# Earlier early-chunk sort schedule, interleaved table-split prologue on TensorE and ScalarE, and a two-part load of the source indices

A Trainium2 kernel in raw Bass, reviewed for correctness before it was run.

## The reference

~~~python
import numpy as np
import jax
import jax.numpy as jnp
def _softmax(x, axis=-1):
    return jax.nn.softmax(x, axis=axis)
def _gelu(x):
    return jax.nn.gelu(x, approximate=True)
def _silu(x):
    return jax.nn.silu(x)
def _sigmoid(x):
    return jax.nn.sigmoid(x)
def _layernorm(x, axis=-1, eps=1e-05):
    m = jnp.mean(x, axis=axis, keepdims=True)
    v = jnp.var(x, axis=axis, keepdims=True)
    return (x - m) / jnp.sqrt(v + eps)
def _scatter_add(tgt, idx, src, axis=0):
    return tgt.at[idx].add(src)
def _segment_sum(src, seg, n):
    return jax.ops.segment_sum(src, seg, n)
kernel_name = 'mk_gnn_resnorm_d1_gnn_r32_e8a216'
def setup_inputs(seed: int=0):
    np.random.seed(seed)
    _w = jnp.asarray
    def _rec_inputs():
        import jax
        import jax.numpy as jnp
        _gk = jax.random.key(seed)
        x = -0.0005121 + 1.001 * jax.random.normal(jax.random.fold_in(_gk, 1), (3125, 64), jnp.float32)
        _s = jax.random.randint(jax.random.fold_in(_gk, 2), (25000,), 0, 3125, jnp.int32)
        _d = jax.random.randint(jax.random.fold_in(_gk, 3), (25000,), 0, 3125, jnp.int32)
        _loop = jnp.arange(3125, dtype=jnp.int32)
        src = jnp.concatenate([_s, _d, _loop])
        dst = jnp.concatenate([_d, _s, _loop])
        _o = jnp.argsort(dst, stable=True)
        src = src[_o]
        dst = dst[_o]
        edge_weight1 = jax.random.uniform(jax.random.fold_in(_gk, 12), (53125, 1), jnp.float32, 0.0, 0.999999)
        return (x, src, dst, edge_weight1)
    x, src, dst, edge_weight1 = _rec_inputs()
    def _L0_gnn_setup():
        import jax, jax.numpy as jnp
        import numpy as np
        N_NODES = 50000
        N_EDGES = 25000
        NODE_NF = 64
        HIDDEN_NF = 128
        def _linear_params(key, fan_in, fan_out):
            kw, kb = jax.random.split(key)
            bound = 1.0 / np.sqrt(fan_in)
            W = jax.random.uniform(kw, (fan_in, fan_out), minval=-bound, maxval=bound, dtype=jnp.float32)
            b = jax.random.uniform(kb, (fan_out,), minval=-bound, maxval=bound, dtype=jnp.float32)
            return (W, b)
        key = jax.random.key(seed)
        ks = jax.random.split(key, 8)
        h = jax.random.normal(ks[0], (N_NODES, NODE_NF), dtype=jnp.float32)
        row = jax.random.randint(ks[1], (N_EDGES,), 0, N_NODES)
        col = jax.random.randint(ks[2], (N_EDGES,), 0, N_NODES)
        dist = jax.random.uniform(ks[3], (N_EDGES, 1), dtype=jnp.float32)
        eW1, eb1 = _linear_params(ks[4], 2 * NODE_NF + 1, HIDDEN_NF)
        eW2, eb2 = _linear_params(ks[5], HIDDEN_NF, HIDDEN_NF)
        nW1, nb1 = _linear_params(ks[6], HIDDEN_NF + NODE_NF, HIDDEN_NF)
        nW2, nb2 = _linear_params(ks[7], HIDDEN_NF, NODE_NF)
        return {'h': h, 'row': row, 'col': col, 'dist': dist, 'eW1': eW1, 'eb1': eb1, 'eW2': eW2, 'eb2': eb2, 'nW1': nW1, 'nb1': nb1, 'nW2': nW2, 'nb2': nb2}
    _L0_gnn_all = _L0_gnn_setup()
    _L0_gnn_in = {k: v for k, v in _L0_gnn_all.items() if k in ('eW1', 'eb1', 'eW2', 'eb2', 'nW1', 'nb1', 'nW2', 'nb2')}
    del _L0_gnn_all
    return {'x': x, 'src': src, 'dst': dst, 'edge_weight1': edge_weight1, 'L0_gnn_eW1': _L0_gnn_in['eW1'], 'L0_gnn_eb1': _L0_gnn_in['eb1'], 'L0_gnn_eW2': _L0_gnn_in['eW2'], 'L0_gnn_eb2': _L0_gnn_in['eb2'], 'L0_gnn_nW1': _L0_gnn_in['nW1'], 'L0_gnn_nb1': _L0_gnn_in['nb1'], 'L0_gnn_nW2': _L0_gnn_in['nW2'], 'L0_gnn_nb2': _L0_gnn_in['nb2']}
def reference(x, src, dst, edge_weight1, L0_gnn_eW1, L0_gnn_eb1, L0_gnn_eW2, L0_gnn_eb2, L0_gnn_nW1, L0_gnn_nb1, L0_gnn_nW2, L0_gnn_nb2):
    import jax
    import jax.numpy as jnp
    def _L0_gnn_ref(h, row, col, dist, eW1, eb1, eW2, eb2, nW1, nb1, nW2, nb2):
        import jax, jax.numpy as jnp
        import numpy as np
        N_NODES = 50000
        N_EDGES = 25000
        NODE_NF = 64
        HIDDEN_NF = 128
        def _linear_params(key, fan_in, fan_out):
            kw, kb = jax.random.split(key)
            bound = 1.0 / np.sqrt(fan_in)
            W = jax.random.uniform(kw, (fan_in, fan_out), minval=-bound, maxval=bound, dtype=jnp.float32)
            b = jax.random.uniform(kb, (fan_out,), minval=-bound, maxval=bound, dtype=jnp.float32)
            return (W, b)
        edge_in = jnp.concatenate([h[row], h[col], dist], axis=1)
        e = jax.nn.silu(edge_in @ eW1 + eb1)
        e = jax.nn.silu(e @ eW2 + eb2)
        agg = jax.ops.segment_sum(e, row, num_segments=h.shape[0])
        node_in = jnp.concatenate([h, agg], axis=1)
        out = jax.nn.silu(node_in @ nW1 + nb1) @ nW2 + nb2
        return out
    x = _layernorm(x + _L0_gnn_ref(x, src, dst, edge_weight1, L0_gnn_eW1, L0_gnn_eb1, L0_gnn_eW2, L0_gnn_eb2, L0_gnn_nW1, L0_gnn_nb1, L0_gnn_nW2, L0_gnn_nb2), axis=-1)
    return x
_drawn_inputs = setup_inputs
def setup_inputs(seed=0):
    import zlib
    import numpy as np
    out = dict(_drawn_inputs(seed))
    spreads = {}
    factors = {'edge_weight1': 39.441, 'L0_gnn_nb1': 4.257}
    for name, (base, spread) in spreads.items():
        noise = np.random.default_rng([zlib.crc32(name.encode()), seed]).standard_normal(out[name].shape)
        drawn = base * np.exp(spread * noise) if base else spread * noise
        out[name] = jnp.asarray(drawn.astype(out[name].dtype))
    for name, factor in factors.items():
        out[name] = (out[name] * factor).astype(out[name].dtype)
    return out
~~~

## The kernel before

This version passed the check below.

Parts that the change does not touch are left out, as marked.

~~~python
from contextlib import ExitStack
import concourse.bass as bass
from concourse import mybir
F32 = mybir.dt.float32
BF16 = mybir.dt.bfloat16
I32 = mybir.dt.int32
ALU = mybir.AluOpType
ACT = mybir.ActivationFunctionType
AX = mybir.AxisListType
ENG = mybir.EngineType
NODES, NF, HID = 3125, 64, 128
EDGES = 53125
LO = 125
WIN = NODES // LO
EP = 125
ECOL = EDGES // EP
SLOT = 128
GT = 4
SPLITS = 3
EPS = 1e-5
ROUND = 1.5 * 2.0 ** 23
LOAD = [50, 30, 40, 46, 52, 52, 52, 52, 51]
CHUNKS = len(LOAD)
COL0 = [sum(LOAD[:k]) for k in range(CHUNKS)]
EVEN = [n + n % 2 for n in LOAD]
LEFT = WIN * (SLOT - 1)
# ... lines 27 to 29 left out
FULL = [full_tiles(k) for k in range(CHUNKS)]
COLS = [n + WIN for n in FULL]
SURE = [-(-(EP * sum(LOAD[:k + 1]) - LEFT) // SLOT) for k in range(CHUNKS)]
FLUSH = EDGES // SLOT
TILES = FLUSH + WIN
GROUPS = TILES // GT
TABLE = 512
CMAX, NMAX, BATCH = max(COLS), max(EVEN), 6
V = 4
HALF = WIN // 2 + 1
WSPLIT = [(0, HALF), (HALF, WIN)]
RING = 6
ENC = 8192
TAG = 1 << 29
assert sum(LOAD) == ECOL and TILES % GT == 0 and all(n % 2 == 0 for n in LOAD[:-1]) and V * CMAX <= 512
assert all(EP * COL0[k] // SLOT + FULL[k] <= TABLE for k in range(CHUNKS)) and EP * max(LOAD) + SLOT <= 8000
def chunk_of(g):
    for k in range(CHUNKS):
        if GT * (g + 1) <= SURE[k]:
            return k
    return CHUNKS - 1
def batches(k):
    return [(a, min(BATCH, LOAD[k] - a)) for a in range(0, LOAD[k], BATCH)]
MATCH, SCAN, TOTAL, OFFSET, SUM, SLOTS, DEST, WINDOW, SORT, READ, CARRY, CLOSE, ENCODE, NODE_X, RESIDUAL = (
    "match", "scan", "total", "offset", "sum", "slots", "dest", "window", "sort", "read", "carry", "close", "encode",
    "node_x", "residual")
VECTOR, TENSOR = {}, {}
def at(table, step, *parts):
    table.setdefault(step, []).extend(parts)
def sorts(k, *steps):
    for i, s in enumerate(steps):
        at(VECTOR, s, (SORT, k, i))
        at(TENSOR, s, (SORT, k, i))
    assert len(steps) == len(batches(k))
def plan():
    at(TENSOR, 0, (CARRY, 1, 0))
    sorts(1, 1, 1, 1, 2, 2)
    at(TENSOR, 2, (CLOSE, 1, 0))
    at(VECTOR, 3, (READ, 1, 0), (ENCODE, 2, 0), (MATCH, 2, 0), (SCAN, 2, 0), (SCAN, 2, 1), (TOTAL, 2, 0))
    at(TENSOR, 6, (CARRY, 2, 0))
    at(TENSOR, 5, (OFFSET, 2, 0))
    at(VECTOR, 5, (OFFSET, 2, 0), (SUM, 2, 0))
    at(TENSOR, 6, (DEST, 2, 0))
    at(VECTOR, 6, (SUM, 2, 1), (SLOTS, 2, 0))
    at(VECTOR, 7, (DEST, 2, 0))
    at(TENSOR, 7, (WINDOW, 2, 0))
    at(VECTOR, 8, (WINDOW, 2, 0))
    sorts(2, 8, 8, 8, 9, 9, 10, 10)
    at(TENSOR, 10, (CLOSE, 2, 0))
    at(VECTOR, 10, (ENCODE, 3, 0), (MATCH, 3, 0))
    at(VECTOR, 11, (READ, 2, 0), (SCAN, 3, 0), (SCAN, 3, 1), (TOTAL, 3, 0))
    at(TENSOR, 12, (OFFSET, 3, 0))
    at(VECTOR, 12, (ENCODE, 4, 0))
    at(VECTOR, 13, (OFFSET, 3, 0), (SUM, 3, 0))
    at(TENSOR, 13, (CARRY, 3, 0))
    at(TENSOR, 14, (DEST, 3, 0))
    at(VECTOR, 14, (SUM, 3, 1), (SLOTS, 3, 0), (DEST, 3, 0))
    at(TENSOR, 14, (WINDOW, 3, 0))
    at(VECTOR, 15, (WINDOW, 3, 0))
    sorts(3, 15, 15, 16, 16, 17, 17, 18, 18)
    at(TENSOR, 18, (CLOSE, 3, 0))
    at(VECTOR, 19, (READ, 3, 0))
    for k in range(4, CHUNKS):
        a = 17 + 12 * (k - 4)
        at(VECTOR, a - 2, (MATCH, k, 0))
        at(VECTOR, a - 1, (SCAN, k, 0))
        at(VECTOR, a, (SCAN, k, 1), (TOTAL, k, 0))
        at(TENSOR, a, (OFFSET, k, 0))
        at(VECTOR, a + 2, (OFFSET, k, 0))
        at(TENSOR, a + 2, (DEST, k, 0))
        at(VECTOR, a + 3, (SUM, k, 0))
        at(VECTOR, a + 4, (DEST, k, 0))
        at(TENSOR, a + 4, (WINDOW, k, 0))
        at(VECTOR, a + 5, (SUM, k, 1))
        at(TENSOR, a + 6, (CARRY, k, 0))
        at(VECTOR, a + 6, (WINDOW, k, 0), (SLOTS, k, 0))
        steps = [23, 23, 24, 25, 25, 26, 27, 27, 28] if k == 4 else list(range(a + 6, a + 6 + len(batches(k))))
        sorts(k, *steps)
        last = steps[-1]
        at(TENSOR, last, (CLOSE, k, 0))
        at(VECTOR, last + 2, (READ, k, 0))
    for n in range(6):
        at(TENSOR, 84 + 2 * n, (NODE_X, n, 0))
    for i in range(4):
        at(VECTOR, 85 + 2 * i, (RESIDUAL, 0, i))
plan()
assert all((READ, k, 0) in sum((VECTOR.get(s, []) for s in range(SURE[k - 1] // GT - 1)), []) for k in range(1, CHUNKS))
CODED = {0: (0, COL0[1]), 1: (COL0[1], COL0[2]), 2: (COL0[2], COL0[3]), 3: (COL0[3], COL0[4]), 4: (COL0[4], ECOL)}
CODED_STEP = {4: 2, 12: 3, 14: 4}
CARRY_AT = {s: k for s, parts in TENSOR.items() for name, k, i in parts if name == CARRY}
BAT0 = [sum(len(batches(j)) for j in range(k)) for k in range(CHUNKS)]
FLUSH_GROUP = FLUSH // GT
SPANS = [(max(0, GT * n - FLUSH % GT), GT * n + GT - FLUSH % GT) for n in range(TILES // GT - FLUSH_GROUP)]
assert SPANS[-1][1] == WIN
PAIRS = [(b, min(b + 2, WIN)) for b in range(0, WIN, 2)]
PAIR_SPANS = [(a, min(a + 4, len(PAIRS))) for a in range(0, len(PAIRS), 4)]
PARTS = [(s, b, min(b + 4, WIN)) for s in range(1, SPLITS) for b in range(0, WIN, 4)]
USE_PQ = len(PAIR_SPANS)
USE_PARTS = USE_PQ + len(PAIRS)
USES = USE_PARTS + len(PARTS)
def part_use(s, b1):
    if s == 0:
        return USE_PQ + (b1 + 1) // 2 - 1
    return USE_PARTS + PARTS.index((s, (b1 - 1) // 4 * 4, b1))
OUT_SPANS = [(0, SPANS[1][1])] + SPANS[2:]
OUTS = len(OUT_SPANS)
LAST_SPLIT = [(0, 13), (13, 21), (21, WIN)]
ACT_SQUARES = (0, 1, 3)
ROWS = [(0, 112), (112, LO)]
def build(nc, x, src, dst, edge_weight, eW1, eb1, eW2, eb2, nW1, nb1, nW2, nb2, out):
    with ExitStack() as ctx:
        def sb(name, shape, dt=F32):
            return ctx.enter_context(nc.sbuf_tensor(name, shape, dt))
        def ps(name, shape, dt=F32):
            return ctx.enter_context(nc.psum_tensor(name, shape, dt))
        def sem(name):
            return ctx.enter_context(nc.semaphore(name))
        q_table = nc.dram_tensor("q_table", [NODES, HID], F32).ap()
# ... lines 148 to 240 left out
        flat_ps = [t[:].rearrange("p v c -> p (v c)") for t in sort_ps]
        earlier_ps = [t[0:EP, 0:WIN] for t in flat_ps]
        all_ps = [t[0:EP, 32:32 + WIN] for t in flat_ps]
        dest_ps = [t[0:V * WIN, 64:65] for t in flat_ps]
        upto_ps = [t[0:WIN, 66:67] for t in flat_ps]
        window_ps = [t[0:1, 128:256] for t in flat_ps]
        pre_ps = [ps(f"pre_ps{i}", [128, 512]) for i in range(2)]
        e_ps = [ps(f"e_ps{i}", [128, 512]) for i in range(2)]
        seg_ps = ps("seg_ps", [128, 512])
        y_banks = [e_ps[1], turn_ps, pre_ps[0], e_ps[0], turn_ps, pre_ps[0]]
        hid_banks = [flat_ps[0], flat_ps[1]] * 3 + [pre_ps[1]]
        work_ps = [pre_ps[0], pre_ps[1], e_ps[0], e_ps[1]]
        names = ("src_in dst_in w_landed x_in w1_in b2_in_sem w2_in nodes_in iotas_ready fills_ready zeros_ready "
                 "v_done ident_ready consts_ready agg_clear work_ready work_read wc_in "
                 "b2_ps_ready b2_copied q_stored enc_ready load_ready "
                 "totals_ready offsets_ready dest_ready dests_ready upto_ready window_ready window_read rest_ready restT_ready "
                 "to_ready hots_ready sort_mm sorted_ready index_ready sort_read w_split w_full w_parted "
                 "hot_ready w_placed hotT_ps_ready hotT_ready hot32_ready pre_ready h1_ready e_ready e2_ready seg_ready "
                 "agg_added agg_whole hx_ps_ready hx_ready x_centred hid_ps_ready hid_summed hid_ready y_ready y_read ln_var ln_squares ln_sd ln_done out_stored").split()
        (src_in, dst_in, w_landed, x_in, w1_in, b2_in_sem, w2_in, nodes_in, iotas_ready, fills_ready, zeros_ready,
         v_done, ident_ready, consts_ready, agg_clear, work_ready, work_read, wc_in,
         b2_ps_ready, b2_copied, q_stored, enc_ready, load_ready,
         totals_ready, offsets_ready, dest_ready, dests_ready, upto_ready, window_ready, window_read, rest_ready, restT_ready,
         to_ready, hots_ready, sort_mm, sorted_ready, index_ready, sort_read, w_split, w_full, w_parted,
         hot_ready, w_placed, hotT_ps_ready, hotT_ready, hot32_ready, pre_ready, h1_ready, e_ready, e2_ready, seg_ready,
         agg_added, agg_whole, hx_ps_ready, hx_ready, x_centred, hid_ps_ready, hid_summed, hid_ready, y_ready, y_read, ln_var, ln_squares, ln_sd, ln_done, out_stored) = (
            sem(n) for n in names)
        rows_in = [sem(f"rows_in{i}") for i in range(RING)]
        HOTS = 1 + V
        FILLS = 7
        def table(t, t0, n, width):
            flat = t[:].rearrange("p t e -> p (t e)")
            at = slice(t0 * width, (t0 + n) * width) if isinstance(t0, int) else bass.ds(t0 * width, n * width)
            return flat[:, at].rearrange("p (t e) -> p t e", e=width)
        def windows_of(t, n):
            b0, b1 = SPANS[n]
            return t[:, 0:(b1 - b0) * LO].rearrange("p (b l) -> p b l", b=b1 - b0)
        block = ctx.enter_context(nc.Block())
        @block.sync
        def _(sp):
            for a, b in ROWS:
                sp.dma_start(src_i[a:b, :], src.rearrange("(p t) -> p t", p=EP)[a:b, :]).then_inc(src_in, 16)
            for a, b in ROWS:
                sp.dma_start(w_in[a:b, :], edge_weight.rearrange("(p t) o -> p (t o)", p=EP)[a:b, :]).then_inc(w_landed, 16)
            for a, b in ROWS:
                sp.dma_start(dst_i[a:b, :], dst.rearrange("(p t) -> p t", p=EP)[a:b, :]).then_inc(dst_in, 16)
            sp.dma_start(eb1_sb[:], eb1.rearrange("(f a) -> f a", a=1)).then_inc(w2_in, 16)
            sp.dma_start(bw_in[:, 0, :], eb2.rearrange("(a f) -> a f", a=1)).then_inc(b2_in_sem, 16)
            sp.dma_start(bw_in[:, 1, :], eW1[2 * NF:2 * NF + 1, :]).then_inc(b2_in_sem, 16)
            sp.dma_start(w2_sb[:], eW2).then_inc(w2_in, 16)
            for e in range(2):
                sp.dma_start(n1x_sb[NF * e:NF * e + NF, e, :], nW1[0:NF, :]).then_inc(nodes_in, 16)
            sp.dma_start(n1a_sb[:], nW1[NF:NF + HID, :]).then_inc(nodes_in, 16)
            sp.dma_start(nb1_sb[:], nb1.rearrange("(f a) -> f a", a=1)).then_inc(nodes_in, 16)
            sp.dma_start(n2_sb[:], nW2).then_inc(nodes_in, 16)
            sp.dma_start(nb2_sb[:], nb2.rearrange("(a f) -> a f", a=1).to_broadcast([LO, NF])).then_inc(nodes_in, 16)
            q_rows_out = q_table.rearrange("(p b) f -> p b f", b=WIN)
            for n0, n1 in ((0, 7), (7, len(PAIRS))):
                sp.wait_ge(work_read, USE_PQ + n1)
                b0, b1 = PAIRS[n0][0], PAIRS[n1 - 1][1]
                for a, b in ROWS:
                    sp.dma_start(q_rows_out[a:b, b0:b1, :], q_sb[a:b, b0:b1, :]).then_inc(q_stored, 16)
            sp.wait_ge(b2_copied, SPLITS)
            sp.dma_start(p_table[LO:128].rearrange("p b s f -> p b (s f)"),
                         bw_part[:, 1].rearrange("p s f -> p (s f)").unsqueeze(1).to_broadcast([SPLITS, WIN, SPLITS * HID])) \
                .then_inc(wc_in, 16)
            for i, (b0, b1) in enumerate(LAST_SPLIT):
                sp.wait_ge(ln_done, i + 1)
                for a, b in ROWS:
                    sp.dma_start(out.rearrange("(p b) f -> p b f", b=WIN)[a:b, b0:b1, :],
                                 yc[a:b, b0:b1, :]).then_inc(out_stored, 16)
            sp.wait_ge(out_stored, 32 * len(LAST_SPLIT))
        @block.scalar
        def _(act):
            A = nc.scalar
            for a, b in ROWS:
                act.dma_start(x_sb[a:b, :], x.rearrange("(p b) f -> p (b f)", b=WIN)[a:b, :]).then_inc(x_in, 16)
            for e in range(2):
                act.dma_start(w1_sb[NF * e:NF * e + NF, :, e, :],
                              eW1[0:2 * NF, :].rearrange("(q p) f -> p q f", q=2)).then_inc(w1_in, 16)
            def clear(t):
                A.activation(t[:], ones[:, 0:1].to_broadcast([HID, NODES]), ACT.Copy, scale=0.0).then_inc(agg_clear, 1)
            act.wait_ge(fills_ready, 1)
            clear(agg[0])
            def twice(values):
# ... lines 326 to 328 left out
            def load_twice(v, a, b):
                t = w_in if v == 0 else enc_i[:, v - 1, :]
                A.activation(load[:, a:b, v, :], twice(high(t, a, b)), ACT.Copy).then_inc(load_ready, 1)
            def load_coded(k):
                act.wait_ge(enc_ready, k + 1)
                for v in range(1, V):
                    load_twice(v, *CODED[k])
            def split_weights(k):
# ... lines 337 to 343 left out
                for s in range(SPLITS):
                    if s == 1:
                        act.wait_ge(w_split, k + 1)
                    for t0, size, cols in where:
                        if cols.start:
                            last.then_inc(w_full, 1)
                            act.wait_ge(w_full, s + 1)
                        last = A.activation(table(w_parts, t0, size, SPLITS)[:, :, s], parts[s][:, cols], ACT.Copy)
                    if s == 0 and k < CHUNKS - 1:
                        A.activation(rest[:], bank[:, :, n:n + WIN], ACT.Copy).then_inc(rest_ready, 1)
                last.then_inc(w_parted, 1)
            def starts(k):
                return nc.values_load_multi_w_load_instructions(
                    queue_i[0:1, k:k + 1], engines=(ENG.Activation,), min_val=0, max_val=EP * COL0[k] // SLOT,
                    skip_runtime_bounds_check_because="no more full tiles than edges / 128")[1][0]
            for n, (q0, q1) in enumerate(PAIR_SPANS):
                act.wait_ge(work_ready, n + 1)
                r = 2 * NF if 2 * q1 <= WIN else NF
                A.activation(xT[0:r, q0:q1, :],
                             work_ps[n % 4][0:r, 0:(q1 - q0) * LO].rearrange("p (b l) -> p b l", b=q1 - q0),
                             ACT.Copy).then_inc(work_read, 1)
            for q, (b0, b1) in enumerate(PAIRS):
                n = b1 - b0
                act.wait_ge(work_ready, USE_PQ + q + 1)
                both = work_ps[(USE_PQ + q) % 4][0:LO, 0:2 * n * HID].rearrange("p (q b f) -> p q b f", q=2, b=n)
                A.activation(p_table[0:LO, b0:b1, 0, :], both[:, 0], ACT.Copy)
                A.activation(q_sb[:, b0:b1, :], both[:, 1], ACT.Copy).then_inc(work_read, 1)
                if q == 2:
                    act.wait_ge(w_landed, 32)
                    load_twice(0, 0, ECOL)
                if q == 6:
                    load_coded(0)
            for s in range(SPLITS):
                act.wait_ge(b2_ps_ready, s + 1)
                A.activation(bw_part[:, :, s, :], seg_ps[0:SPLITS, 0:2 * HID].rearrange("p (a f) -> p a f", a=2), ACT.Copy).then_inc(b2_copied, 1)
            act.wait_ge(b2_ps_ready, SPLITS + 1)
            A.activation(b2_rows[:], seg_ps[0:SPLITS, 2 * HID:3 * HID].unsqueeze(1).to_broadcast([SPLITS, GT, HID]),
                         ACT.Copy).then_inc(b2_copied, 1)
            clear(agg[1])
            for i, (s, b0, b1) in enumerate(PARTS):
                act.wait_ge(work_ready, USE_PARTS + i + 1)
                A.activation(p_table[0:LO, b0:b1, s, :],
                             work_ps[(USE_PARTS + i) % 4][0:LO, 0:(b1 - b0) * HID].rearrange("p (b f) -> p b f", b=b1 - b0),
                             ACT.Copy).then_inc(work_read, 1)
                if i == 8:
                    split_weights(0)
            act.wait_ge(w2_in, 32)
            def place_weights(g):
                act.wait_ge(hot_ready, g + 1)
                if g == 0 or chunk_of(g) != chunk_of(g - 1):
                    act.wait_ge(w_parted, chunk_of(g) + 1)
                A.activation(hot[:, g % 3, :, LO:128], w_parts[:, GT * g:GT * g + GT, :], ACT.Copy).then_inc(w_placed, 1)
            def convert(g):
                if g >= 4:
                    act.wait_ge(seg_ready, g - 3)
                A.activation(hot32[:, g % 4], hot[:, g % 3, :, 0:LO], ACT.Copy).then_inc(hot32_ready, 1)
            def turned(g):
                act.wait_ge(hotT_ps_ready, g + 1)
                if g >= 2:
                    act.wait_ge(pre_ready, g - 1)
                if g in CARRY_AT:
                    A.activation(restT[:], restT_ps, ACT.Copy).then_inc(restT_ready, 1)
                A.activation(hotT[:, g % 2, :], hotT_ps, ACT.Copy).then_inc(hotT_ready, 1)
            def silu1(m):
                act.wait_ge(pre_ready, m + 1)
# ... lines 409 to 416 left out
            def node_x(n):
                b0, b1 = SPANS[n]
                act.wait_ge(hx_ps_ready, n + 1)
                act.wait_ge(q_stored, 64)
                A.activation(hx[:, b0 * LO:b1 * LO], hid_banks[n][:, 0:(b1 - b0) * LO], ACT.Copy).then_inc(hx_ready, 1)
            def hidden(n):
                b0, b1 = SPANS[n]
                if n == 0:
                    act.wait_ge(nodes_in, 96)
                if n < 6:
                    act.wait_ge(hid_summed, n + 1)
                    before_silu = hid_sb[:, n % 2, :]
                else:
                    act.wait_ge(hid_ps_ready, n + 1)
                    before_silu = hid_banks[n]
                if n >= 5:
                    act.wait_ge(y_ready, n - 4)
                A.activation(hT[:, n % 4, 0:(b1 - b0) * LO] if n else hT_first[:], before_silu[:, 0:(b1 - b0) * LO], ACT.Silu,
                             bias=nb1_sb[:, 0:1]).then_inc(hid_ready, 1)
            def squares(i):
                act.wait_ge(y_read, i + 1)
                for b in range(*OUT_SPANS[i]):
                    summed = sum(OUT_SPANS[j][1] - OUT_SPANS[j][0] for j in ACT_SQUARES if j < i) + b - OUT_SPANS[i][0]
                    act.wait_ge(ln_var, summed)
                    A.activation(square[:], yc[:, b, :], ACT.Square, accum_out=stat[:, 1, b:b + 1]).then_inc(ln_var, 1)
            def deviation(i):
                b0, b1 = LAST_SPLIT[i]
                act.wait_ge(ln_var, sum(OUT_SPANS[j][1] - OUT_SPANS[j][0] for j in ACT_SQUARES if OUT_SPANS[j][1] <= b1))
                act.wait_ge(ln_squares, sum(1 for j in range(OUTS) if j not in ACT_SQUARES and OUT_SPANS[j][1] <= b1))
                A.activation(stat[:, 2, b0:b1], stat[:, 1, b0:b1], ACT.Sqrt, bias=eps_sb[:, 0:1],
                             scale=1.0 / NF).then_inc(ln_sd, 1)
            place_weights(0)
            turned(0)
            convert(0)
            load_coded(1)
            for m in range(GROUPS):
                if m >= 1:
                    silu2(m - 1)
                for name, k, i in VECTOR.get(m - 1, ()):
                    if name == READ:
                        split_weights(k)
                if m + 1 < GROUPS:
                    place_weights(m + 1)
                silu1(m)
                if m + 1 < GROUPS:
                    turned(m + 1)
                    convert(m + 1)
                if m in CODED_STEP:
                    load_coded(CODED_STEP[m])
                for name, n, i in TENSOR.get(m, ()):
                    if name == NODE_X:
                        node_x(n)
# ... lines 469 to 478 left out
            hidden(6)
            act.wait_ge(fills_ready, FILLS)
            deviation(0)
            squares(3)
# ... lines 483 to 485 left out
        def _(pool):
            P = nc.gpsimd
            P.iota(part_i[:], pattern=[[0, 1]], base=0, channel_multiplier=1).then_inc(iotas_ready, 1)
            P.iota(iota_i[:], pattern=[[1, 512]], base=0, channel_multiplier=0).then_inc(iotas_ready, 1)
            P.iota(dest_i[:], pattern=[[128, V], [1, WIN]], base=0, channel_multiplier=0).then_inc(iotas_ready, 1)
            fills = [(ones[:], 1.0), (ones3[:], 1.0), (run_prev[:], 0.0), (carried[:], 0.0), (win_b[:, ECOL:ECOL + 1], -1.0),
                     (queue_f[:], 0.0), (eps_sb[:], EPS)]
            zeros = [(w1_sb[NF:2 * NF, :, 0, :], 0.0), (w1_sb[0:NF, :, 1, :], 0.0), (xT[NF:2 * NF, len(PAIRS) - 1, :], 0.0),
                     (n1x_sb[NF:2 * NF, 0, :], 0.0), (n1x_sb[0:NF, 1, :], 0.0)]
            P.memset(fills[0][0], 1.0).then_inc(fills_ready, 1)
            pool.wait_ge(fills_ready, 1)
            for n, (t, value) in enumerate(zeros):
                pool.wait_ge(zeros_ready, n)
                P.memset(t, value).then_inc(zeros_ready, 1)
            pool.wait_ge(zeros_ready, len(zeros))
            for n, (t, value) in enumerate(fills):
                if n:
                    pool.wait_ge(fills_ready, n)
                    P.memset(t, value).then_inc(fills_ready, 1)
            pool.wait_ge(q_stored, 64)
            for g in range(GROUPS):
# ... lines 507 to 516 left out
        def _(pe):
            def mm(o, lhsT, rhs, start, stop, **kw):
                return nc.tensor.matmul(o, lhsT, rhs, start=start, stop=stop, **kw)
            def sort(k, i):
                c, n = COLS[k], BAT0[k] + i
                a, m = batches(k)[i]
# ... lines 523 to 528 left out
                last.then_inc(sort_mm, 1)
            def part(name, k, i):
                if name == OFFSET:
                    pe.wait_ge(totals_ready, k + 1)
# ... lines 533 to 549 left out
                elif name == NODE_X:
                    node_x(k)
            pe.wait_ge(x_in, 32)
            pe.wait_ge(ident_ready, 1)
            for n, (q0, q1) in enumerate(PAIR_SPANS):
                for q in range(q0, q1):
                    b0, b1 = PAIRS[q]
                    last = nc.tensor.transpose(work_ps[n % 4][0:(b1 - b0) * NF, (q - q0) * LO:(q - q0 + 1) * LO],
                                               x_sb[:, b0 * NF:b1 * NF], ident_f[0:LO, 0:LO])
                last.then_inc(work_ready, 1)
            pe.wait_ge(w1_in, 32)
            pe.wait_ge(zeros_ready, 3)
            for q, (b0, b1) in enumerate(PAIRS):
                n = b1 - b0
                pe.wait_ge(work_read, max(q // 4, USE_PQ + q - 4) + 1)
                mm(work_ps[(USE_PQ + q) % 4][0:LO, 0:2 * n * HID].rearrange("p (q b f) -> p q b f", q=2, b=n),
                   xT[0:n * NF, q, :], w1_sb[0:n * NF, :, 0:n, :], True, True).then_inc(work_ready, 1)
                if q == 3:
                    pe.wait_ge(consts_ready, 1)
                    pe.wait_ge(fills_ready, FILLS)
                    part(OFFSET, 0, 0)
                if q == 8:
                    part(DEST, 0, 0)
            def p_part(i):
                s, b0, b1 = PARTS[i]
                u = USE_PARTS + i
                o = work_ps[u % 4][0:LO, 0:(b1 - b0) * HID]
                pe.wait_ge(work_read, max(u - 4, part_use(s - 1, b1)) + 1)
                for b in range(b0, b1, 2):
                    n = min(2, b1 - b)
                    mm(o[:, (b - b0) * HID:(b - b0 + n) * HID], xT[0:n * NF, b // 2, :],
                       w1_sb[0:n * NF, 0, 0:n, :].rearrange("p b f -> p (b f)"), b == b0, False)
                for t in range(s):
                    last = mm(o, minus_b[0:LO, 0:LO], p_table[0:LO, b0:b1, t, :], False, t == s - 1)
                last.then_inc(work_ready, 1)
            parts = iter(range(len(PARTS)))
            def p_parts(n):
                for _ in range(n):
                    p_part(next(parts))
            pe.wait_ge(b2_in_sem, 32)
            for s in range(SPLITS):
                if s:
                    pe.wait_ge(b2_copied, s)
                last = mm(seg_ps[0:SPLITS, 0:2 * HID], ones[0:1, 0:SPLITS], bw_in[:].rearrange("p a f -> p (a f)"), True, s == 0)
                for t in range(s):
                    last = mm(seg_ps[0:SPLITS, 0:2 * HID], minus_b[0:SPLITS, 0:SPLITS], bw_part[:, :, t, :], False, t == s - 1)
                last.then_inc(b2_ps_ready, 1)
            pe.wait_ge(b2_copied, SPLITS)
            for s in range(SPLITS):
                last = mm(seg_ps[0:SPLITS, 2 * HID:3 * HID], pick_b[:, SPLITS * s:SPLITS * (s + 1)], bw_part[:, 0, s, :],
                          s == 0, s == SPLITS - 1)
            last.then_inc(b2_ps_ready, 1)
            part(WINDOW, 0, 0)
            p_parts(3)
            for i in range(len(batches(0))):
                sort(0, i)
                if i in (3, 6):
                    p_parts(1)
            def turn(g):
                pe.wait_ge(w_placed, g + 1)
                if g >= 1:
                    pe.wait_ge(hotT_ready, g)
                for j in range(GT):
                    last = nc.tensor.transpose(hotT_ps[:, j * 128:(j + 1) * 128], hot[:, g % 3, j, :], ident_b[:])
                if g in CARRY_AT:
                    pe.wait_ge(rest_ready, CARRY_AT[g])
                    last = nc.tensor.transpose(restT_ps, rest[:].rearrange("p v b -> p (v b)"), ident_b[:])
                last.then_inc(hotT_ps_ready, 1)
            p_flat = p_table[:].rearrange("p b s f -> p (b s f)")
            def first_layer(m):
                if m == 0 or chunk_of(m) != chunk_of(m - 1):
                    pe.wait_ge(w_split, chunk_of(m) + 1)
                windows = nc.values_load_multi_w_load_instructions(
                    p_at[0:1, GT * m:GT * m + GT], engines=(ENG.PE,), min_val=0, max_val=(WIN - 1) * SPLITS * HID,
                    skip_runtime_bounds_check_because="a window's number is a count of 24 comparisons")[1]
                pe.wait_ge(rows_in[m % RING], 16 * GT * (m // RING + 1))
# ... lines 626 to 628 left out
                for j in range(GT):
                    o = pre_ps[m % 2][:, j * 128:(j + 1) * 128]
                    mm(o, q_rows[:, m % RING, j, :], ident_f[:], True, False, is_transpose=True)
                    for s in range(SPLITS):
                        last = mm(o, p_flat[:, bass.ds(windows[j] + s * HID, HID)],
                                  hotT[:, m % 2, j * 128:(j + 1) * 128], False, s == SPLITS - 1)
# ... lines 635 to 662 left out
            def node_x(n):
                pe.wait_ge(w_parted, CHUNKS)
                pe.wait_ge(nodes_in, 96)
                pe.wait_ge(zeros_ready, 5)
                if n >= 2:
                    pe.wait_ge(hx_ready, n - 1)
# ... lines 669 to 679 left out
            def node_out(i):
                b0, b1 = OUT_SPANS[i]
                n = i + 1
                pe.wait_ge(hid_ready, n + 1)
                if i == 0:
                    pe.wait_ge(x_centred, 1)
                if i >= 4:
                    pe.wait_ge(y_read, i - 2)
                for b in range(b0, b1):
                    at = b - SPANS[n][0]
                    h = hT_first[:] if at < 0 else hT[:, n % 4, at * LO:(at + 1) * LO]
                    last = mm(y_banks[i][0:LO, (b - b0) * NF:(b - b0 + 1) * NF], h, n2_sb[:], True, True)
                last.then_inc(y_ready, 1)
            p_parts(3)
            part(OFFSET, 1, 0)
            p_parts(2)
            part(DEST, 1, 0)
            p_parts(4)
            part(WINDOW, 1, 0)
            pe.wait_ge(work_read, USES)
            pe.wait_ge(wc_in, 16)
            pe.wait_ge(b2_copied, SPLITS + 1)
            pe.wait_ge(w2_in, 32)
            turn(0)
            for m in range(GROUPS):
                first_layer(m)
                if m >= 1:
                    segment(m - 1)
                if m + 1 < GROUPS:
                    turn(m + 1)
                for name, k, i in TENSOR.get(m, ()):
                    if name != CARRY:
                        part(name, k, i)
                if m == GROUPS - 1:
                    pe.wait_ge(y_read, 1)
# ... lines 715 to 730 left out
        def _(dve):
            D = nc.vector
# ... lines 733 to 739 left out
            def then(ins):
                done(mark(ins))
            dve.wait_ge(iotas_ready, 3)
            mark(D.tensor_copy(part_f[:], part_i[:]))
            then(D.tensor_copy(iota_f[:], iota_i[:]))
# ... lines 745 to 769 left out
            added, picked, scanned = {}, {}, {}
            def part(name, k, i):
                if name == RESIDUAL:
                    residual(i)
# ... lines 774 to 868 left out
            def residual(i):
                wide = [LO, WIN, NF]
                if i == 0:
                    dve.wait_ge(nodes_in, 96)
                    then(D.tensor_tensor(yc, yc, nb2_sb[:].unsqueeze(1).to_broadcast(wide), ALU.add))
                    then(D.tensor_reduce(n2_sum[:], n2_sb[:], AX.X, ALU.add))
# ... lines 875 to 889 left out
            def pairs(ap):
                return ap.rearrange("p v (a b) -> p v a b", b=2)
            def sort(k, i):
                c, n = COLS[k], BAT0[k] + i
                a, m = batches(k)[i]
# ... lines 895 to 908 left out
                for v in range(V):
                    D.tensor_tensor(pairs(load_hot[:, q, 0:m, v, 0:c]), pairs(col_hot[:, q, 0:m, 0:c]),
                                    each(load[:, c0:c0 + m, v, :], c), ALU.mult).then_inc(hots_ready, 1)
            def read_sorted(k):
                n, c = FULL[k], COLS[k]
# ... lines 914 to 920 left out
                if k == 0:
                    dve.wait_ge(sort_mm, len(batches(0)))
                else:
                    dve.wait_ge(sorted_ready, k)
# ... lines 925 to 956 left out
            def add_segments(m):
                if m <= FLUSH_GROUP:
# ... lines 959 to 962 left out
                    for j in range(GT):
                        if m * GT + j >= 2:
                            dve.wait_ge(agg_added, m * GT + j - 1)
                        o = agg[j % 2][:, bass.ds(windows[j], LO)]
                        D.tensor_tensor(o, o, seg_ps[:, j * LO:(j + 1) * LO], ALU.add).then_inc(agg_added, 1)
                else:
                    dve.wait_ge(agg_whole, m - FLUSH_GROUP + 1)
                    dve.wait_ge(seg_ready, m + 1)
                    for j in range(GT):
                        o = agg[0][:, (GT * m + j - FLUSH) * LO:(GT * m + j - FLUSH + 1) * LO]
                        D.tensor_tensor(o, o, seg_ps[:, j * LO:(j + 1) * LO], ALU.add).then_inc(agg_added, 1)
            def merge(n):
                b0, b1 = SPANS[n]
# ... lines 976 to 1001 left out
            def scale(i):
# ... lines 1003 to 1005 left out
                D.tensor_tensor(yc[:, b0:b1, :], yc[:, b0:b1, :],
                                stat[:, 0, b0:b1].unsqueeze(2).to_broadcast([LO, b1 - b0, NF]), ALU.mult).then_inc(ln_done, 1)
            dve.wait_ge(fills_ready, FILLS)
            dve.wait_ge(src_in, 32)
            nodes(*CODED[0])
            for name, i in ((MATCH, 0), (SCAN, 0), (SCAN, 1), (TOTAL, 0)):
                part(name, 0, i)
            dve.wait_ge(w_landed, 32)
            dve.wait_ge(dst_in, 32)
            encode(*CODED[0])
            for name, i in ((OFFSET, 0), (SUM, 0), (SUM, 1), (DEST, 0), (SLOTS, 0), (SORT, 0), (SORT, 1), (WINDOW, 0)):
                part(name, 0, i)
            for i in range(2, len(batches(0))):
                sort(0, i)
            read_sorted(0)
            one_hots(0)
            for name, i in ((ENCODE, 0), (MATCH, 0), (SCAN, 0), (SCAN, 1), (TOTAL, 0), (OFFSET, 0), (SUM, 0), (DEST, 0), (SUM, 1),
                            (SLOTS, 0), (WINDOW, 0)):
                part(name, 1, i)
            dve.wait_ge(agg_clear, 2)
            for m in range(GROUPS):
                if m >= 2:
                    add_segments(m - 2)
                if m + 1 < GROUPS:
                    one_hots(m + 1)
                for name, k, i in VECTOR.get(m, ()):
                    part(name, k, i)
                n = m - FLUSH_GROUP - 2
                if n == 0:
# ... lines 1035 to 1053 left out
_INS = ["x", "src", "dst", "edge_weight1", "L0_gnn_eW1", "L0_gnn_eb1", "L0_gnn_eW2", "L0_gnn_eb2",
        "L0_gnn_nW1", "L0_gnn_nb1", "L0_gnn_nW2", "L0_gnn_nb2"]
def kernel(**inputs):
# ... lines 1057 to 1062 left out
    for name in _INS:
        a = _np.ascontiguousarray(inputs[name])
        arrays[f"in_{name}_dram"] = a
        args.append(nc.dram_tensor(f"in_{name}_dram", a.shape, _mybir.dt.from_np(a.dtype), kind="ExternalInput").ap())
    args.append(nc.dram_tensor("out_0_dram", (NODES, NF), _mybir.dt.float32, kind="ExternalOutput").ap())
# ... lines 1068 to 1071 left out
~~~

## The change

The change shortens the prologue and brings the sorting of the first chunks forward. Only the source-index columns of chunk 0 are loaded first, and the remainder follows behind the weights and destinations under its own semaphore. TensorE and ScalarE fill the latency of the three-way bias split with table-split parts and the first sort batch. The code words of chunk 1 are prepared earlier in ScalarE's prologue, sorts of chunk 1 start one step sooner and those of chunks 2 and 3 several steps sooner, and all later chunks move two steps earlier.

~~~diff
--- before.py
+++ after.py
@@ -62,36 +62,33 @@
         at(TENSOR, s, (SORT, k, i))
     assert len(steps) == len(batches(k))
 def plan():
     at(TENSOR, 0, (CARRY, 1, 0))
-    sorts(1, 1, 1, 1, 2, 2)
-    at(TENSOR, 2, (CLOSE, 1, 0))
-    at(VECTOR, 3, (READ, 1, 0), (ENCODE, 2, 0), (MATCH, 2, 0), (SCAN, 2, 0), (SCAN, 2, 1), (TOTAL, 2, 0))
-    at(TENSOR, 6, (CARRY, 2, 0))
-    at(TENSOR, 5, (OFFSET, 2, 0))
-    at(VECTOR, 5, (OFFSET, 2, 0), (SUM, 2, 0))
-    at(TENSOR, 6, (DEST, 2, 0))
-    at(VECTOR, 6, (SUM, 2, 1), (SLOTS, 2, 0))
-    at(VECTOR, 7, (DEST, 2, 0))
-    at(TENSOR, 7, (WINDOW, 2, 0))
-    at(VECTOR, 8, (WINDOW, 2, 0))
-    sorts(2, 8, 8, 8, 9, 9, 10, 10)
-    at(TENSOR, 10, (CLOSE, 2, 0))
-    at(VECTOR, 10, (ENCODE, 3, 0), (MATCH, 3, 0))
-    at(VECTOR, 11, (READ, 2, 0), (SCAN, 3, 0), (SCAN, 3, 1), (TOTAL, 3, 0))
-    at(TENSOR, 12, (OFFSET, 3, 0))
-    at(VECTOR, 12, (ENCODE, 4, 0))
-    at(VECTOR, 13, (OFFSET, 3, 0), (SUM, 3, 0))
-    at(TENSOR, 13, (CARRY, 3, 0))
-    at(TENSOR, 14, (DEST, 3, 0))
-    at(VECTOR, 14, (SUM, 3, 1), (SLOTS, 3, 0), (DEST, 3, 0))
-    at(TENSOR, 14, (WINDOW, 3, 0))
-    at(VECTOR, 15, (WINDOW, 3, 0))
-    sorts(3, 15, 15, 16, 16, 17, 17, 18, 18)
-    at(TENSOR, 18, (CLOSE, 3, 0))
-    at(VECTOR, 19, (READ, 3, 0))
+    sorts(1, 0, 0, 1, 1, 1)
+    at(TENSOR, 1, (CLOSE, 1, 0))
+    at(VECTOR, 2, (READ, 1, 0), (ENCODE, 2, 0), (MATCH, 2, 0), (SCAN, 2, 0), (SCAN, 2, 1), (TOTAL, 2, 0))
+    at(TENSOR, 2, (OFFSET, 2, 0))
+    at(VECTOR, 3, (OFFSET, 2, 0), (SUM, 2, 0), (SUM, 2, 1))
+    at(TENSOR, 3, (DEST, 2, 0))
+    at(VECTOR, 4, (DEST, 2, 0), (SLOTS, 2, 0))
+    at(TENSOR, 4, (WINDOW, 2, 0))
+    at(TENSOR, 5, (CARRY, 2, 0))
+    sorts(2, 4, 4, 5, 5, 6, 6, 6)
+    at(VECTOR, 4, (WINDOW, 2, 0))
+    at(TENSOR, 6, (CLOSE, 2, 0))
+    at(VECTOR, 7, (READ, 2, 0), (ENCODE, 3, 0), (MATCH, 3, 0), (SCAN, 3, 0), (SCAN, 3, 1), (TOTAL, 3, 0))
+    at(TENSOR, 7, (OFFSET, 3, 0))
+    at(VECTOR, 8, (OFFSET, 3, 0), (SUM, 3, 0), (SUM, 3, 1))
+    at(TENSOR, 8, (DEST, 3, 0))
+    at(VECTOR, 9, (DEST, 3, 0), (SLOTS, 3, 0), (ENCODE, 4, 0))
+    at(TENSOR, 9, (WINDOW, 3, 0))
+    at(TENSOR, 10, (CARRY, 3, 0))
+    sorts(3, 10, 10, 11, 11, 12, 12, 13, 13)
+    at(VECTOR, 10, (WINDOW, 3, 0))
+    at(TENSOR, 13, (CLOSE, 3, 0))
+    at(VECTOR, 14, (READ, 3, 0))
     for k in range(4, CHUNKS):
-        a = 17 + 12 * (k - 4)
+        a = 15 + 12 * (k - 4)
         at(VECTOR, a - 2, (MATCH, k, 0))
         at(VECTOR, a - 1, (SCAN, k, 0))
         at(VECTOR, a, (SCAN, k, 1), (TOTAL, k, 0))
         at(TENSOR, a, (OFFSET, k, 0))
@@ -102,9 +99,9 @@
         at(TENSOR, a + 4, (WINDOW, k, 0))
         at(VECTOR, a + 5, (SUM, k, 1))
         at(TENSOR, a + 6, (CARRY, k, 0))
         at(VECTOR, a + 6, (WINDOW, k, 0), (SLOTS, k, 0))
-        steps = [23, 23, 24, 25, 25, 26, 27, 27, 28] if k == 4 else list(range(a + 6, a + 6 + len(batches(k))))
+        steps = [21, 21, 22, 23, 23, 24, 25, 25, 26] if k == 4 else list(range(a + 6, a + 6 + len(batches(k))))
         sorts(k, *steps)
         last = steps[-1]
         at(TENSOR, last, (CLOSE, k, 0))
         at(VECTOR, last + 2, (READ, k, 0))
@@ -114,9 +111,9 @@
         at(VECTOR, 85 + 2 * i, (RESIDUAL, 0, i))
 plan()
 assert all((READ, k, 0) in sum((VECTOR.get(s, []) for s in range(SURE[k - 1] // GT - 1)), []) for k in range(1, CHUNKS))
 CODED = {0: (0, COL0[1]), 1: (COL0[1], COL0[2]), 2: (COL0[2], COL0[3]), 3: (COL0[3], COL0[4]), 4: (COL0[4], ECOL)}
-CODED_STEP = {4: 2, 12: 3, 14: 4}
+CODED_STEP = {3: 2, 8: 3, 10: 4}
 CARRY_AT = {s: k for s, parts in TENSOR.items() for name, k, i in parts if name == CARRY}
 BAT0 = [sum(len(batches(j)) for j in range(k)) for k in range(CHUNKS)]
 FLUSH_GROUP = FLUSH // GT
 SPANS = [(max(0, GT * n - FLUSH % GT), GT * n + GT - FLUSH % GT) for n in range(TILES // GT - FLUSH_GROUP)]
@@ -249,16 +246,16 @@
         seg_ps = ps("seg_ps", [128, 512])
         y_banks = [e_ps[1], turn_ps, pre_ps[0], e_ps[0], turn_ps, pre_ps[0]]
         hid_banks = [flat_ps[0], flat_ps[1]] * 3 + [pre_ps[1]]
         work_ps = [pre_ps[0], pre_ps[1], e_ps[0], e_ps[1]]
-        names = ("src_in dst_in w_landed x_in w1_in b2_in_sem w2_in nodes_in iotas_ready fills_ready zeros_ready "
+        names = ("src_in src_rest_in dst_in w_landed x_in w1_in b2_in_sem w2_in nodes_in iotas_ready fills_ready zeros_ready "
                  "v_done ident_ready consts_ready agg_clear work_ready work_read wc_in "
                  "b2_ps_ready b2_copied q_stored enc_ready load_ready "
                  "totals_ready offsets_ready dest_ready dests_ready upto_ready window_ready window_read rest_ready restT_ready "
                  "to_ready hots_ready sort_mm sorted_ready index_ready sort_read w_split w_full w_parted "
                  "hot_ready w_placed hotT_ps_ready hotT_ready hot32_ready pre_ready h1_ready e_ready e2_ready seg_ready "
                  "agg_added agg_whole hx_ps_ready hx_ready x_centred hid_ps_ready hid_summed hid_ready y_ready y_read ln_var ln_squares ln_sd ln_done out_stored").split()
-        (src_in, dst_in, w_landed, x_in, w1_in, b2_in_sem, w2_in, nodes_in, iotas_ready, fills_ready, zeros_ready,
+        (src_in, src_rest_in, dst_in, w_landed, x_in, w1_in, b2_in_sem, w2_in, nodes_in, iotas_ready, fills_ready, zeros_ready,
          v_done, ident_ready, consts_ready, agg_clear, work_ready, work_read, wc_in,
          b2_ps_ready, b2_copied, q_stored, enc_ready, load_ready,
          totals_ready, offsets_ready, dest_ready, dests_ready, upto_ready, window_ready, window_read, rest_ready, restT_ready,
          to_ready, hots_ready, sort_mm, sorted_ready, index_ready, sort_read, w_split, w_full, w_parted,
@@ -277,14 +274,17 @@
             return t[:, 0:(b1 - b0) * LO].rearrange("p (b l) -> p b l", b=b1 - b0)
         block = ctx.enter_context(nc.Block())
         @block.sync
         def _(sp):
-            for a, b in ROWS:
-                sp.dma_start(src_i[a:b, :], src.rearrange("(p t) -> p t", p=EP)[a:b, :]).then_inc(src_in, 16)
+            def load_nodes(c0, c1, landed):
+                for a, b in ROWS:
+                    sp.dma_start(src_i[a:b, c0:c1], src.rearrange("(p t) -> p t", p=EP)[a:b, c0:c1]).then_inc(landed, 16)
+            load_nodes(*CODED[0], src_in)
             for a, b in ROWS:
                 sp.dma_start(w_in[a:b, :], edge_weight.rearrange("(p t) o -> p (t o)", p=EP)[a:b, :]).then_inc(w_landed, 16)
             for a, b in ROWS:
                 sp.dma_start(dst_i[a:b, :], dst.rearrange("(p t) -> p t", p=EP)[a:b, :]).then_inc(dst_in, 16)
+            load_nodes(COL0[1], ECOL, src_rest_in)
             sp.dma_start(eb1_sb[:], eb1.rearrange("(f a) -> f a", a=1)).then_inc(w2_in, 16)
             sp.dma_start(bw_in[:, 0, :], eb2.rearrange("(a f) -> a f", a=1)).then_inc(b2_in_sem, 16)
             sp.dma_start(bw_in[:, 1, :], eW1[2 * NF:2 * NF + 1, :]).then_inc(b2_in_sem, 16)
             sp.dma_start(w2_sb[:], eW2).then_inc(w2_in, 16)
@@ -372,22 +372,30 @@
                     act.wait_ge(w_landed, 32)
                     load_twice(0, 0, ECOL)
                 if q == 6:
                     load_coded(0)
+            def copy_part(i):
+                s, b0, b1 = PARTS[i]
+                act.wait_ge(work_ready, USE_PARTS + i + 1)
+                A.activation(p_table[0:LO, b0:b1, s, :],
+                             work_ps[(USE_PARTS + i) % 4][0:LO, 0:(b1 - b0) * HID].rearrange("p (b f) -> p b f", b=b1 - b0),
+                             ACT.Copy).then_inc(work_read, 1)
             for s in range(SPLITS):
+                if s:
+                    copy_part(s - 1)
                 act.wait_ge(b2_ps_ready, s + 1)
-                A.activation(bw_part[:, :, s, :], seg_ps[0:SPLITS, 0:2 * HID].rearrange("p (a f) -> p a f", a=2), ACT.Copy).then_inc(b2_copied, 1)
+                A.activation(bw_part[:, :, s, :], seg_ps[0:SPLITS, 0:2 * HID].rearrange("p (a f) -> p a f", a=2),
+                             ACT.Copy).then_inc(b2_copied, 1)
             act.wait_ge(b2_ps_ready, SPLITS + 1)
             A.activation(b2_rows[:], seg_ps[0:SPLITS, 2 * HID:3 * HID].unsqueeze(1).to_broadcast([SPLITS, GT, HID]),
                          ACT.Copy).then_inc(b2_copied, 1)
             clear(agg[1])
-            for i, (s, b0, b1) in enumerate(PARTS):
-                act.wait_ge(work_ready, USE_PARTS + i + 1)
-                A.activation(p_table[0:LO, b0:b1, s, :],
-                             work_ps[(USE_PARTS + i) % 4][0:LO, 0:(b1 - b0) * HID].rearrange("p (b f) -> p b f", b=b1 - b0),
-                             ACT.Copy).then_inc(work_read, 1)
-                if i == 8:
+            for i in range(2, len(PARTS)):
+                copy_part(i)
+                if i == 7:
                     split_weights(0)
+                if i == 9:
+                    load_coded(1)
             act.wait_ge(w2_in, 32)
             def place_weights(g):
                 act.wait_ge(hot_ready, g + 1)
                 if g == 0 or chunk_of(g) != chunk_of(g - 1):
@@ -447,9 +455,8 @@
                              scale=1.0 / NF).then_inc(ln_sd, 1)
             place_weights(0)
             turned(0)
             convert(0)
-            load_coded(1)
             for m in range(GROUPS):
                 if m >= 1:
                     silu2(m - 1)
                 for name, k, i in VECTOR.get(m - 1, ()):
@@ -585,26 +592,27 @@
             parts = iter(range(len(PARTS)))
             def p_parts(n):
                 for _ in range(n):
                     p_part(next(parts))
+            part(WINDOW, 0, 0)
             pe.wait_ge(b2_in_sem, 32)
             for s in range(SPLITS):
                 if s:
+                    p_parts(1)
                     pe.wait_ge(b2_copied, s)
                 last = mm(seg_ps[0:SPLITS, 0:2 * HID], ones[0:1, 0:SPLITS], bw_in[:].rearrange("p a f -> p (a f)"), True, s == 0)
                 for t in range(s):
                     last = mm(seg_ps[0:SPLITS, 0:2 * HID], minus_b[0:SPLITS, 0:SPLITS], bw_part[:, :, t, :], False, t == s - 1)
                 last.then_inc(b2_ps_ready, 1)
+            sort(0, 0)
             pe.wait_ge(b2_copied, SPLITS)
             for s in range(SPLITS):
                 last = mm(seg_ps[0:SPLITS, 2 * HID:3 * HID], pick_b[:, SPLITS * s:SPLITS * (s + 1)], bw_part[:, 0, s, :],
                           s == 0, s == SPLITS - 1)
             last.then_inc(b2_ps_ready, 1)
-            part(WINDOW, 0, 0)
-            p_parts(3)
-            for i in range(len(batches(0))):
+            for i in range(1, len(batches(0))):
                 sort(0, i)
-                if i in (3, 6):
+                if i in (1, 3, 5, 7):
                     p_parts(1)
             def turn(g):
                 pe.wait_ge(w_placed, g + 1)
                 if g >= 1:
@@ -691,12 +699,13 @@
                     last = mm(y_banks[i][0:LO, (b - b0) * NF:(b - b0 + 1) * NF], h, n2_sb[:], True, True)
                 last.then_inc(y_ready, 1)
             p_parts(3)
             part(OFFSET, 1, 0)
-            p_parts(2)
+            p_parts(1)
             part(DEST, 1, 0)
-            p_parts(4)
+            p_parts(1)
             part(WINDOW, 1, 0)
+            p_parts(3)
             pe.wait_ge(work_read, USES)
             pe.wait_ge(wc_in, 16)
             pe.wait_ge(b2_copied, SPLITS + 1)
             pe.wait_ge(w2_in, 32)
@@ -1018,8 +1027,9 @@
             for i in range(2, len(batches(0))):
                 sort(0, i)
             read_sorted(0)
             one_hots(0)
+            dve.wait_ge(src_rest_in, 32)
             for name, i in ((ENCODE, 0), (MATCH, 0), (SCAN, 0), (SCAN, 1), (TOTAL, 0), (OFFSET, 0), (SUM, 0), (DEST, 0), (SUM, 1),
                             (SLOTS, 0), (WINDOW, 0)):
                 part(name, 1, i)
             dve.wait_ge(agg_clear, 2)
~~~

## The check

The check is the build for the chip, then a run in the instruction-level simulator with its race detector on. The run must end, and the outputs must be finite and agree with the reference within bounds. The ways it can end:

A. it passes
B. a data race: two accesses to the same memory (SBUF, PSUM or DRAM) that nothing orders, a PSUM bank conflict among them
C. a semaphore race: a wait that different increments can meet, or an increment or clear that is not ordered with a wait and can change what the wait sees
D. deadlock or hang: instructions wait on each other for ever, whether the build finds the cycle, the simulator stops, or the run times out
E. NaN or inf turns up in an output or on the way
F. wrong values: finite, but they differ from the reference by more than the check allows
G. a read of memory that was never written or still holds another tile's data, or an access out of bounds
H. the build refuses the kernel: no space, an operand or instruction that the hardware rules do not allow, or a check of the builder such as low-precision accumulation
I. the chip stops the program with an error

## The review, before the run

**Build-time counts.** `batches` gives 9, 5, 7, 8, 9 for chunks 0 to 4. The new `sorts` lists have 5, 7, 8 and 9 entries, so they match. The READ assertion needs READ 1 before step 5 (at 2), READ 2 before 12 (at 7), READ 3 before 22 (at 14) and READ 4 before 33 (at 28). READ 5 to 8 fall at 43, 55, 67 and 79, before 46, 58, 71 and 84. The `names` string and the tuple gain `src_rest_in` in the same place.

**Source load.** The two DMAs on `src_in` cover columns 0:50 and total 32. DVE reads only `nodes(*CODED[0])` before `dve.wait_ge(src_rest_in, 32)`, which precedes ENCODE 1 and every later ENCODE. `LOAD[0]` is even, so chunk 0 needs no pad column.

**TensorE and ScalarE prologue.** `PARTS` has 14 entries. PE issues 2 in the bias loop, 4 among the sorts, then 3+1+1+3, which is 14. ACT copies 0 and 1, then 2 to 13, in the same order.
- At s=1 PE issues part 0 and waits for `b2_copied` 1. ACT gives that before `copy_part(0)`. s=2 works the same way.
- Part 5 needs `work_read` 19, which copies 0 and 1 satisfy, so sorts 0 to 8 finish without later copies.
- `copy_part(7)` needs part 7, which follows all chunk-0 sorts. `split_weights(0)` can therefore get `w_split` 1.
- Parts 12 and 13 need 26 and 27 reads (copies 8 and 9), available after `split_weights(0)`.
- `load_coded(1)` needs ENCODE 1. Part 9 already sits behind OFFSET 1, whose TOTAL follows ENCODE 1, so there is no cycle.
- `seg_ps` is rewritten only after the matching `b2_copied`. The sorts and `work_ps` use other banks.

**Main loop, same-step dependences.** To reach its parts of step t, PE needs only `add_segments(t-2)` and `one_hots(t+1)` from DVE step t, both ahead of the DVE parts. OFFSET 2 (PE 2) follows TOTAL 2 (DVE 2). DEST 2 (PE 3) follows DVE OFFSET at 3. WINDOW 2 (PE 4) follows DVE DEST at 4. Chunk 3 repeats this at 7 to 10.

**Code words.** `CODED_STEP` puts `load_coded(2)` at ACT 3 (ENCODE at 2, SORT at 4), 3 at ACT 8 (7, 10) and 4 at ACT 10 (9, 21).

**Carry.** `rest` for chunk 2 is written at ACT 3 and turned at g=5. For chunk 3 it is ACT 8 and g=10. Each `turned` copy precedes the next `split_weights`, and each CLOSE precedes the next `restT` write (1 before 5, 6 before 10, 13 before 21).

**Sort banks.** Taking banks to alternate by chunk, OFFSET 2, 3 and 4 at steps 2, 7 and 15 come after the reads of chunks 0, 1 and 2. ACT's reads are behind them too: `turn(0)`, `turn(5)` and `turn(10)` wait for `rest_ready`.

**Least trusted place.** VECTOR 4 and 10 now run SORT 0, SORT 1 and then WINDOW, while `window_ps` lies in the bank the sort overwrites. PE must wait for the window read before its first sort. That wait is not shown, but chunk 0 already used this DVE order in the passing version, so it must exist. With a ring of two, batches 14 and 15 need `sort_mm` 13 and 14. All 14 earlier batches finish at PE step 1. Batches 21 and 22 need 20 and 21, reached at step 6.

**Second doubt.** ENCODE 4 now falls between SLOTS 3 and SORT 3, a new position. Shared scratch would corrupt slots. It spans 259 columns against `NMAX` 52, so sharing with the slot buffers is unlikely.

**Numerics.** No arithmetic and no accumulation order within a chunk changes.

Chances: A 0.82, B 0.06, C 0.01, D 0.05, E 0.005, F 0.025, G 0.015, H 0.01, I 0.005.

Forecast: A.

## The result

The version passed the check. It also gave the right result on a Trainium2 chip.

## An earlier try

An earlier version of this change failed with a semaphore race:

~~~text
SemaphoreRace: DVE (I-16590) waits for semaphore $100 src_in >= 32, which can be met by SP (I-52) (incremented it to 16), SP (I-53) (incremented it to 32) and also by SP (I-58) (incremented it to 48), SP (I-59) (incremented it to 64): on hardware the wait may pass after either.
~~~

From that version to this one:

~~~diff
--- before.py
+++ after.py
@@ -241,26 +241,26 @@
         dest_ps = [t[0:V * WIN, 64:65] for t in flat_ps]
         upto_ps = [t[0:WIN, 66:67] for t in flat_ps]
         window_ps = [t[0:1, 128:256] for t in flat_ps]
         pre_ps = [ps(f"pre_ps{i}", [128, 512]) for i in range(2)]
         e_ps = [ps(f"e_ps{i}", [128, 512]) for i in range(2)]
         seg_ps = ps("seg_ps", [128, 512])
         y_banks = [e_ps[1], turn_ps, pre_ps[0], e_ps[0], turn_ps, pre_ps[0]]
         hid_banks = [flat_ps[0], flat_ps[1]] * 3 + [pre_ps[1]]
         work_ps = [pre_ps[0], pre_ps[1], e_ps[0], e_ps[1]]
-        names = ("src_in dst_in w_landed x_in w1_in b2_in_sem w2_in nodes_in iotas_ready fills_ready zeros_ready "
+        names = ("src_in src_rest_in dst_in w_landed x_in w1_in b2_in_sem w2_in nodes_in iotas_ready fills_ready zeros_ready "
                  "v_done ident_ready consts_ready agg_clear work_ready work_read wc_in "
                  "b2_ps_ready b2_copied q_stored enc_ready load_ready "
                  "totals_ready offsets_ready dest_ready dests_ready upto_ready window_ready window_read rest_ready restT_ready "
                  "to_ready hots_ready sort_mm sorted_ready index_ready sort_read w_split w_full w_parted "
                  "hot_ready w_placed hotT_ps_ready hotT_ready hot32_ready pre_ready h1_ready e_ready e2_ready seg_ready "
                  "agg_added agg_whole hx_ps_ready hx_ready x_centred hid_ps_ready hid_summed hid_ready y_ready y_read ln_var ln_squares ln_sd ln_done out_stored").split()
-        (src_in, dst_in, w_landed, x_in, w1_in, b2_in_sem, w2_in, nodes_in, iotas_ready, fills_ready, zeros_ready,
+        (src_in, src_rest_in, dst_in, w_landed, x_in, w1_in, b2_in_sem, w2_in, nodes_in, iotas_ready, fills_ready, zeros_ready,
          v_done, ident_ready, consts_ready, agg_clear, work_ready, work_read, wc_in,
          b2_ps_ready, b2_copied, q_stored, enc_ready, load_ready,
          totals_ready, offsets_ready, dest_ready, dests_ready, upto_ready, window_ready, window_read, rest_ready, restT_ready,
          to_ready, hots_ready, sort_mm, sorted_ready, index_ready, sort_read, w_split, w_full, w_parted,
          hot_ready, w_placed, hotT_ps_ready, hotT_ready, hot32_ready, pre_ready, h1_ready, e_ready, e2_ready, seg_ready,
          agg_added, agg_whole, hx_ps_ready, hx_ready, x_centred, hid_ps_ready, hid_summed, hid_ready, y_ready, y_read, ln_var, ln_squares, ln_sd, ln_done, out_stored) = (
             sem(n) for n in names)
         rows_in = [sem(f"rows_in{i}") for i in range(RING)]
         HOTS = 1 + V
@@ -269,27 +269,27 @@
             flat = t[:].rearrange("p t e -> p (t e)")
             at = slice(t0 * width, (t0 + n) * width) if isinstance(t0, int) else bass.ds(t0 * width, n * width)
             return flat[:, at].rearrange("p (t e) -> p t e", e=width)
         def windows_of(t, n):
             b0, b1 = SPANS[n]
             return t[:, 0:(b1 - b0) * LO].rearrange("p (b l) -> p b l", b=b1 - b0)
         block = ctx.enter_context(nc.Block())
         @block.sync
         def _(sp):
-            def nodes_in_part(c0, c1):
+            def load_nodes(c0, c1, landed):
                 for a, b in ROWS:
-                    sp.dma_start(src_i[a:b, c0:c1], src.rearrange("(p t) -> p t", p=EP)[a:b, c0:c1]).then_inc(src_in, 16)
-            nodes_in_part(*CODED[0])
+                    sp.dma_start(src_i[a:b, c0:c1], src.rearrange("(p t) -> p t", p=EP)[a:b, c0:c1]).then_inc(landed, 16)
+            load_nodes(*CODED[0], src_in)
             for a, b in ROWS:
                 sp.dma_start(w_in[a:b, :], edge_weight.rearrange("(p t) o -> p (t o)", p=EP)[a:b, :]).then_inc(w_landed, 16)
             for a, b in ROWS:
                 sp.dma_start(dst_i[a:b, :], dst.rearrange("(p t) -> p t", p=EP)[a:b, :]).then_inc(dst_in, 16)
-            nodes_in_part(COL0[1], ECOL)
+            load_nodes(COL0[1], ECOL, src_rest_in)
             sp.dma_start(eb1_sb[:], eb1.rearrange("(f a) -> f a", a=1)).then_inc(w2_in, 16)
             sp.dma_start(bw_in[:, 0, :], eb2.rearrange("(a f) -> a f", a=1)).then_inc(b2_in_sem, 16)
             sp.dma_start(bw_in[:, 1, :], eW1[2 * NF:2 * NF + 1, :]).then_inc(b2_in_sem, 16)
             sp.dma_start(w2_sb[:], eW2).then_inc(w2_in, 16)
             for e in range(2):
                 sp.dma_start(n1x_sb[NF * e:NF * e + NF, e, :], nW1[0:NF, :]).then_inc(nodes_in, 16)
             sp.dma_start(n1a_sb[:], nW1[NF:NF + HID, :]).then_inc(nodes_in, 16)
             sp.dma_start(nb1_sb[:], nb1.rearrange("(f a) -> f a", a=1)).then_inc(nodes_in, 16)
             sp.dma_start(n2_sb[:], nW2).then_inc(nodes_in, 16)
@@ -1022,19 +1022,19 @@
             dve.wait_ge(w_landed, 32)
             dve.wait_ge(dst_in, 32)
             encode(*CODED[0])
             for name, i in ((OFFSET, 0), (SUM, 0), (SUM, 1), (DEST, 0), (SLOTS, 0), (SORT, 0), (SORT, 1), (WINDOW, 0)):
                 part(name, 0, i)
             for i in range(2, len(batches(0))):
                 sort(0, i)
             read_sorted(0)
             one_hots(0)
-            dve.wait_ge(src_in, 64)
+            dve.wait_ge(src_rest_in, 32)
             for name, i in ((ENCODE, 0), (MATCH, 0), (SCAN, 0), (SCAN, 1), (TOTAL, 0), (OFFSET, 0), (SUM, 0), (DEST, 0), (SUM, 1),
                             (SLOTS, 0), (WINDOW, 0)):
                 part(name, 1, i)
             dve.wait_ge(agg_clear, 2)
             for m in range(GROUPS):
                 if m >= 2:
                     add_segments(m - 2)
                 if m + 1 < GROUPS:
                     one_hots(m + 1)
~~~

## Which parts matter

Each of these was run through the same check:

- the change without its part at lines 383 to 451 (from `for i, (s, b0, b1) in enumerate(PARTS):`) of the kernel before: failed with a data race ("PsumBankConflict: PSUM bank conflict (core 0): PE WRITE(pre_ps1) and the earlier Activation READ(pre_ps1) both use PSUM bank 4, partitions 0-31, and nothing orders them: the earlier instruction is Activation instruction #47 and engine PE is only synchronized with Activation instructions through #44. Two engines may not access one 2048-byte PSUM bank within the same 32-partition quadrant at the same time, reads included and whether or not their bytes overlap (here partitions 0-124 on Activation and 0-124 on PE): the bank is one single-ported RAM per parti")

## Why

**Prologue copies and `work_read`.** This is the place the runs decide. There are 13 `PAIRS` and 4 `PAIR_SPANS`, so `USE_PQ` is 4, `USE_PARTS` is 17 and `USES` is 31. `PARTS` has 14 entries. Part i uses bank `work_ps[u % 4]` with u = 17 + i, so parts 0, 4, 8 and 12 share `pre_ps1`.

PE reuses a bank after `pe.wait_ge(work_read, max(u - 4, part_use(s - 1, b1)) + 1)`. That count means "use u-4 has been read" only if ScalarE copies each part exactly once and in order. It now copies 0 and 1 by `copy_part(s - 1)` in the bias loop, and the rest by `for i in range(2, len(PARTS)):`.

The run without the part at lines 383 to 451 kept the early copies and the old loop over all 14 (and the old place of `load_coded(1)`), so parts 0 and 1 were copied twice. Part 4 waits for 18, which the first copy of part 0 already gives. The second copy of part 0 then reads `pre_ps1` with nothing to hold PE back. The report names that bank, a PE write and an earlier Activation read.

The numbers fit. Counting ScalarE's four DMA starts and its activations from one, the `bw_part` copy at s = 2 is #44, which `pe.wait_ge(b2_copied, SPLITS)` covers. The repeated copy of part 0 is #47. This count is a reconstruction; the report does not name the lines.

**No cycle in the prologue.** Parts 2 to 5 are issued among chunk 0's sorts. Part 5 needs `work_read` 19, which copies 0 and 1 give, so the sorts finish while ScalarE is still ahead of `split_weights(0)`. `load_coded(1)` follows copy 9. PE issues part 9 after OFFSET 1, whose total DVE makes after ENCODE 1.

**Source load.** The earlier try put both pieces on `src_in`. Four DMAs reach 64, and a wait for 32 can be met by a mixture. The Trainium skill's page on DMA explains it: a DMA's engines finish independently and each adds its own share, so two DMAs in flight on one semaphore can fill each other's count. Now `src_in` ends at 32 for columns 0 to 49, and `dve.wait_ge(src_rest_in, 32)` stands before ENCODE 1. Each wait asks for everything its semaphore will ever receive.

**Schedule against code words.** `CODED_STEP = {3: 2, 8: 3, 10: 4}` moved with the sorts. ENCODE 3 is at DVE step 7, `load_coded(3)` at ScalarE trip 8, and SORT 3 at DVE step 10.

ScalarE could get no further than `place_weights(12)` in trip 11, which needs the one-hots that DVE makes at step 11. This assumes that the DVE sort waits for its chunk's `load_ready`, in lines left out.

**Carry.** `turn(g)` waits with `pe.wait_ge(rest_ready, CARRY_AT[g])`. For chunk 2, READ 1 at step 2 gives `split_weights(1)` at ScalarE trip 3. `turn(5)` runs in PE trip 4, one trip later.

**Window before sort.** In step 4 of `TENSOR`, WINDOW is entered before `sorts(2, 4, ...)`, so PE makes the window row before its first sort of that chunk.

**Not settled.** Only one part was run without. Whether moving `load_coded(1)` was needed, how much slack the new steps have, and how the left-out bodies guard the sort banks are known only through the pass as a whole.

## On a chip

A simulator pass covers the paths that the simulator ran and is no proof for a chip; on silicon a DMA's engines post their increments separately, as the Trainium skill's page on DMA states, and a wait that such mixtures could meet is what the race detector reported in the earlier try. Here the version also gave the right result on a Trainium2 chip, which covers the timings of that run and not all others. Whether the change saves time is shown nowhere.

## The review in hindsight

The forecast was right, and the step that decided it is "ACT copies 0 and 1, then 2 to 13, in the same order", together with "Part 5 needs `work_read` 19, which copies 0 and 1 satisfy". The first of those lines is the invariant that the run with a part left out breaks (the second, which rules out a cycle, still holds there): there, copies 0 and 1 are done twice and `work_read` no longer names a bank's last reader.

The source-load paragraph reached the right verdict by the right count: "The two DMAs on `src_in` … total 32". It did not say why the second semaphore has to exist, which is the fault of the earlier try.

The least trusted place was argued from the earlier version: "That wait is not shown, but chunk 0 already used this DVE order in the passing version, so it must exist". The lines are left out, and the pass agrees with the inference without showing the wait.

## What to carry to other kernels

When part of a loop is hoisted out and a counting semaphore stands for "use n has been read", check that the remaining loop skips exactly what was hoisted. A repeated copy reads the bank after the increment that already lets the next writer in, and its extra increment would also let later waits pass early.
When one load is split into pieces that are waited for separately, give each piece its own semaphore, so that each wait asks for the full count that semaphore will receive.
